# A change to a kernel

A Trainium2 kernel in raw Bass. Each change is traced through the code before it is run; then its result is given, and at the end why.

## The inputs

The reference program's inputs, by name, type and shape:

~~~text
x: float32 [32, 128, 128]
ctx_1024: float32 [32, 128, 128]
mask_1x1xSxS2_ik0: int32 [1, 1, 128, 128]
L0_attn_Wq: float32 [128, 128]
L0_attn_bq: float32 [128]
L0_attn_Wk: float32 [32, 128]
L0_attn_bk: float32 [32]
L0_attn_Wv: float32 [32, 128]
L0_attn_bv: float32 [32]
L0_attn_Wo: float32 [128, 128]
L0_attn_bo: float32 [128]
L0_xattn_w_q: float32 [128, 128]
L0_xattn_b_q: float32 [128]
L0_xattn_w_k: float32 [128, 128]
L0_xattn_b_k: float32 [128]
L0_xattn_w_v: float32 [128, 128]
L0_xattn_b_v: float32 [128]
L0_xattn_w_o: float32 [128, 128]
L0_xattn_b_o: float32 [128]
L0_ffn_sg_w: float32 [256, 128]
L0_ffn_su_w: float32 [256, 128]
L0_ffn_sd_w: float32 [128, 256]
L0_ffn_router_w: float32 [8, 128]
L0_ffn_routing_bias: float32 [8]
L0_ffn_wg: float32 [8, 256, 128]
L0_ffn_wu: float32 [8, 256, 128]
L0_ffn_wd: float32 [8, 128, 256]
L1_attn_Wq: float32 [1024, 128]
L1_attn_Wk: float32 [1024, 128]
L1_attn_Wv: float32 [1024, 128]
L1_attn_Wo: float32 [128, 1024]
L1_attn_rel_bias: float32 [32, 16]
L1_xattn_Wq: float32 [128, 128]
L1_xattn_bq: float32 [128]
L1_xattn_Wk: float32 [128, 128]
L1_xattn_bk: float32 [128]
L1_xattn_Wv: float32 [128, 128]
L1_xattn_bv: float32 [128]
L1_xattn_Wo: float32 [128, 128]
L1_xattn_bo: float32 [128]
L1_ffn_router_w: float32 [128, 8]
L1_ffn_w1: float32 [8, 128, 128]
L1_ffn_w2: float32 [8, 128, 128]
L1_ffn_shared_gate_up: float32 [128, 256]
L1_ffn_shared_down: float32 [128, 128]
L1_ffn_shared_gate_w: float32 [128, 1]
~~~

## The kernel

This version passes the check below. Parts that the changes do not touch are left out, as marked.

~~~python
from contextlib import ExitStack
from dataclasses import dataclass
from typing import Callable
import numpy as np
import concourse.bass as bass
from concourse import mybir
ALU = mybir.AluOpType
ACT = mybir.ActivationFunctionType
AX = mybir.AxisListType
F32 = mybir.dt.float32
F32R = mybir.dt.float32r
BF16 = mybir.dt.bfloat16
I32 = mybir.dt.int32
B, S, D = 32, 128, 128
# ... lines 15 to 34 left out
        self.reg, self.k = reg, k
    def batch(self, mul, add=0):
        if self.reg is None:
            return self.k * mul + add
        return self.reg * (self.STEPS * mul) + (self.k * mul + add)
    def group(self, mul, add=0):
# ... lines 41 to 43 left out
    def turn(self, mul, add=0, ahead=0):
# ... lines 45 to 49 left out
    def has(self, lo, hi):
        return self.reg is not None or lo <= self.k <= hi
def need(engine, semaphore, value):
    if isinstance(value, int) and value <= 0:
        return
    engine.wait_ge(semaphore, value)
# ... lines 56 to 102 left out
def joined_steps(engine, lead, lead_emit, emit, first, loops, last, handed=None, ask=0):
# ... lines 104 to 134 left out
        at = [n * i // self.PIECES for i in range(self.PIECES + 1)]
# ... lines 136 to 172 left out
        staging, _, halves, total, factor = self.folds[i]
# ... lines 174 to 182 left out
class Norm:
    SLOTS = 8
    def __init__(self, nc, ctx):
        def sb(label, shape):
            return ctx.enter_context(nc.sbuf_tensor(label, shape, F32))
# ... lines 188 to 201 left out
    def finish(self, nc, pool, slot, batch, n, var_ready, count, finished, step=None, moments=None, var_eps=None):
        ring, these, plain = slice(slot, slot + n), bass.ds(batch, n), slice(0, n)
# ... lines 204 to 211 left out
    def normalise(self, nc, out, x_sb, batch):
        one = bass.ds(batch, 1)
        return nc.vector.tensor_scalar(out, row(x_sb, batch), self.mean[:, one], self.rstd[:, one], ALU.subtract, ALU.mult)
# ... lines 215 to 218 left out
class Opening:
    PIECES = (0, 4, 8, 16, 24, 32)
    def __init__(self, nc, sem, ctx, a, x_sb, norm, ident, identb, by_rel):
        def sb(label, shape, dt=F32):
            return ctx.enter_context(nc.sbuf_tensor(f"load_{label}", shape, dt))
        self.a, self.x_sb, self.norm, self.ident, self.identb, self.by_rel = a, x_sb, norm, ident, identb, by_rel
# ... lines 225 to 240 left out
        these = self.batches(i)
# ... lines 242 to 253 left out
        ident, ident_step = self.ident, self.ident_step
# ... lines 255 to 262 left out
        these = self.batches(i)
# ... lines 264 to 287 left out
def head_attention(nc, sem, name, x_sb, norm, ident, identb, QK, layers, mask, scale, prepare, opening, make_lead, staging, make_follow, handed):
    with ExitStack() as ctx:
        tiles = ExitStack()
        def sb(label, shape, dt=F32):
            return tiles.enter_context(nc.sbuf_tensor(f"{name}_{label}", shape, dt))
        def psum(label, shape, dt=F32):
            return tiles.enter_context(nc.psum_tensor(f"{name}_{label}", shape, dt))
# ... lines 295 to 301 left out
        NL = len(layers)
        NB_ALL, NG_ALL = NL * B, NL * NG
# ... lines 304 to 307 left out
        xn = sb("xn", [S, G, D])
        xnT = [sb(f"xnT{p}", [D, GT]) for p in range(RING)]
# ... lines 310 to 325 left out
        masked = mask is not None
# ... lines 327 to 345 left out
        xnT_ready = sem("xnT_ready")
# ... lines 347 to 350 left out
        v_ready = sem("v_ready")
        split_step = sem("split_step")
# ... lines 353 to 375 left out
        N_SPLIT = 4 + masked
        SPLITS = N_SPLIT + 4
        FIRST, LAST = -2 * FA - 1, NB_ALL + 2
        LOOPS = [(i * B + 4, i * B + (20 if NL > 1 else 12)) for i in range(NL)]
        WORK, BULK = LOOPS[0][1], (-4, 4)
        EACH = 2 if NL > 1 else 1
# ... lines 382 to 388 stand in the diff
            engine.wait_ge(rstd_ready, norm.SLOTS // G + NG_ALL - NG + (group + 1) * MG // G)
        def over(engine):
            engine.wait_ge(x_done, NB_ALL)
        tiles.close()
        staging.close()
        follow = make_follow(ctx, normed, over, opening and opening.stats[:].rearrange("s b c -> s (b c)"))
# ... lines 395 to 417 left out
        def sp_program(sp):
# ... lines 419 to 436 left out
            def emit(t):
                if t.has(1 - MA, NB_ALL - MA):
# ... lines 439 to 442 left out
                    for half in range(HALVES):
                        at = half * BASE + ROWS
# ... lines 445 to 504 left out
                    def did(ins):
                        nonlocal a
                        a += 1
                        ins.then_inc(split_step, 1)
                        pool.wait_ge(split_step, t.group(SPLITS, FA * SPLITS + a))
                        apart(pool, t, turns_pool)
# ... lines 511 to 554 left out
        def dve_program(dve):
# ... lines 556 to 575 left out
            def normalise(t):
                need(dve, xnT_made, t.group(1, FA + 1))
                if layer_of(t, FA + 1) > 0:
                    dve.wait_ge(rstd_ready, t.group(1, FA + 2 - NG + norm.SLOTS // G))
                    apart(dve, t, turns_dve)
                elif lead is not None and t.reg is None and t.k <= 1:
                    dve.wait_ge(lead.rstd_ready, norm.SLOTS // G + (NG if t.k == 1 else t.k // G + FA + 2))
                elif opening is not None and t.reg is None and t.k < LOOPS[0][0]:
                    dve.wait_ge(opening.rstd_ready, 1 + opening.piece_of(min(t.k - FIRST + 1, B - 1) if t.k < LOOPS[0][0] - 2 else B - 1))
                for j in range(G):
                    last = norm.normalise(nc, xn[:, j, :], x_sb, t.group(G, (FA + 1 - layer_of(t, FA + 1) * NG) * G + j))
                last.then_inc(xn_ready, 1)
# ... lines 588 to 595 left out
            def emit(t):
# ... lines 597 to 614 left out
                if t.has(-MA, NB_ALL - MA - 1):
# ... lines 616 to 619 left out
                    nc.vector.tensor_tensor(shift[:, :, 1, :], neg_max[:], shift[:, :, 0, :], ALU.subtract).then_inc(shift_ready, 1)
                if t.has(2, NB_ALL + 1):
                    dve.wait_ge(x_done, t.batch(1, -1))
                    apart(dve, t, turns_dve)
                    norm.take_stats(nc, x_sb, (t.k - 2) % norm.SLOTS, t.batch(1, -2 - layer_at(t, -2) * B)).then_inc(stats_taken, 1)
# ... lines 625 to 630 left out
                if odd and t.has(3, NB_ALL + 1):
# ... lines 632 to 635 left out
                    for j in range(G):
                        last = norm.aggregate(nc, (t.k - 3 + j) % norm.SLOTS)
                    last.then_inc(moments_ready, 1)
# ... lines 639 to 649 stand in the diff
                if masked and t.reg is None and t.k == lead.join - 3:
                    read_masks()
            joined_steps(dve, lead, lead_emit, emit, FIRST, LOOPS, LAST, handed, 3)
            follow.dve(dve)
        def act_program(act):
# ... lines 655 to 657 left out
            def exp_unit(t, u):
# ... lines 659 to 661 left out
                nc.scalar.activation(E[:, half, heads.start:heads.stop, :], ps_exp[:, u % 2, :].rearrange("k (h q) -> k h q", h=HU), ACT.Exp,
                                     scale=scale).then_inc(exp_done, 1)
            def emit(t):
# ... lines 665 to 668 left out
                if nxt:
                    q = (t.k + MA - 1) % 2
                    act.wait_ge(shiftT_made, t.batch(1, MA))
                    need(act, shift_placed[q], t.group(32, 32))
                    nc.scalar.copy(shiftT[q][:], ps_shiftT).then_inc(shiftT_ready, 1)
                if prev:
# ... lines 675 to 681 stand in the diff
                if front:
                    act.wait_ge(xnT_made, t.group(1, FA + 1))
                    need(act, qk_made, t.group(1, FA + 1 - RING))
                    need(act, v_made, t.group(1, FA + 1 - RING))
                    nc.scalar.copy(xnT[slot(t, FA)][:], ps_xv[:, 0, :]).then_inc(xnT_ready, 1)
# ... lines 687 to 697 left out
                if t.k % 2 == 0 and t.has(-2 * VA, 2 * NG_ALL - 2 - 2 * VA):
# ... lines 699 to 702 left out
                    nc.scalar.copy(v_heads(V[slot(t, VA)])[:, :, :, 0:HD], ps_xv[:, 1, :].rearrange("s (j h d) -> s j h d", j=G, d=HD)).then_inc(v_ready, 1)
# ... lines 704 to 724 left out
                if t.reg is None:
                    if t.k == NB_ALL - 3:
                        act.wait_ge(prep_lo, SPLIT_PIECES + Prepare.PIECES)
# ... lines 728 to 735 stand in the diff
            if opening is not None:
                pe.wait_ge(opening.ident_step, 3)
# ... lines 738 to 740 left out
            def take_banks(t):
# ... lines 742 to 747 left out
                if t.k == 0:
                    pe.wait_ge(lead.pT_ready, B)
                    pe.wait_ge(lead.v_ready, NG)
# ... lines 751 to 753 left out
            def scores(t, u):
# ... lines 755 to 775 left out
                for i in range(HU):
                    if with_max:
                        rows, h = rows_of(max_half, ROWS), max_heads[i]
                        last_max = nc.tensor.matmul(ps_max[:, u % 2, i * S:(i + 1) * S], QK[q_of][rows, 0, h, max_of], QK[q_of][rows, 1, h, max_of],
                                                    start=not masked, stop=True, skip_group_check=masked)
                    if with_exp:
                        rows, h = rows_of(exp_half, ROWS + SHIFT), exp_heads[i]
# ... lines 783 to 788 left out
            def values(t, u):
# ... lines 790 to 795 left out
                for i, h in enumerate(heads):
                    at = half * HH + h
# ... lines 798 to 847 left out
            def emit(t):
# ... lines 849 to 872 left out
                if even and t.has(-2 * VA, 2 * NG_ALL - 2 - 2 * VA):
                    project_v(t)
                if prev:
                    turn_o(t)
# ... lines 877 to 887 stand in the diff
                lead.pe(t)
            joined_steps(pe, lead, lead_emit, emit, FIRST, LOOPS, LAST, handed)
            follow.pe(pe)
        return Program(sp_program, pool_program, dve_program, act_program, pe_program)
KVH, WD = 4, 64
FEAT = KVH * WD
# ... lines 894 to 916 left out
def shared_heads(nc, sem, name, x_sb, norm, ident, folded, bias, ctx, bank_scores, bank_pT_v, bank_o, bank_xy, bank_k, bank_q):
    def sb(label, shape, dt=F32, side="left"):
        return ctx.enter_context(nc.sbuf_tensor(f"{name}_{label}", shape, dt, side=side))
    wq, wk, wv, wo = folded
    xn = sb("xn", [S, G, D], side="right")
    xnT = [sb(f"xnT{p}", [D, GT], side="right") for p in range(RING)]
# ... lines 923 to 930 left out
    probs = sb("probs", [S, KVH, S])
# ... lines 932 to 941 left out
    qk_made, qk_ready, v_made, v_ready = sem("qk_made"), sem("qk_ready"), sem("v_made"), sem("v_ready")
# ... lines 943 to 947 left out
    FG, AHEAD, BEGUN = 3, 3, 16
    FIRST, LAST, LOOPS = -2 * FG - 1, B + 1, []
# ... lines 950 to 960 left out
    def normalise(t):
        need(dve, xT_made, t.group(1, FG + 1))
        for j in range(G):
            last = norm.normalise(nc, xn[:, j, :], x_sb, t.group(G, (FG + 1) * G + j))
        last.then_inc(xn_ready, 1)
# ... lines 966 to 1110 left out
MG = 4
NMG = B // MG
MT = MG * S
EXP = 8
SLOTS = 16
# ... lines 1116 to 1119 left out
class Turn(At):
    STEPS = 2
    def uses(self, mul, add=0):
        k = self.k // 2 + add
        return mul * k if self.reg is None else self.reg * mul + mul * k
# ... lines 1125 to 1133 left out
class Follow:
# ... lines 1135 to 1140 left out
    pool: Callable
    dve_front: Callable
    dve_logits: Callable
    dve_choose: Callable
    dve_combine: Callable
# ... lines 1146 to 1153 stand in the diff
    chunks = CHUNKS[layer]
    rows = EXP + layer
    C = len(chunks)
    n_up = sum(up for _, up in chunks)
    UPS = 3 if n_up == C else 1
    GATES = 2 if n_up == C else 3
    HB = 3 if n_up == C else 6
# ... lines 1161 to 1189 stand in the diff
    route_step, squashed, combined = sem("route_step"), sem("squashed"), sem("combined")
# ... lines 1191 to 1208 stand in the diff
    act_ready, weighted, hidden_ready = sem("act_ready"), sem("weighted"), sem("hidden_ready")
    hi_ready, lo_dve, lo_pool = sem("hi_ready"), sem("lo_dve"), sem("lo_pool")
# ... lines 1211 to 1216 left out
    AHEAD = GATES
    HEAD_ROWS = 2
    share_head, x_stored = sem("share_head"), sem("x_stored")
    FIRST, LAST, LOOP_FROM, LOOP_TO = -1, NMG + 1, 3, NMG - 1
    both = [c for c in range(C) if chunks[c][0] is not None and chunks[c][1]]
    up_at = {c: i for i, c in enumerate(c for c in range(C) if chunks[c][1])}
    lo_by_pool = [c for c in range(C) if not sigmoid_top2 and c % 2 == 0 and c < EXP]
    lo_by_dve = [c for c in range(C) if c not in lo_by_pool]
    EVAC_C, TURN_C = 1, 3
    EARLY = LAG // 2 if n_up == C else 2
    SECOND = {"logits": (0, 2), "squash": (0, 4), "find0": (0, 6), "mark0": (0, 8), "find1": (0, 9), "mark1": (0, 11), "write": (0, 12),
# ... lines 1228 to 1233 stand in the diff
        return slice(h * n // 2, (h + 1) * n // 2)
    def buffer(t, c, group=0):
        return ((t.k + group) * C + c) % HB
    def before(of, c):
        return sum(x <= c for x in of)
    def wait_lo(engine, t, c, group=0):
# ... lines 1240 to 1242 left out
    def as_group(tile):
        return tile.rearrange("f (b t) -> f b t", b=MG)
    def sp_start(sp):
        for dst, src in ((router, w["router"]), (router_bias, w["router_bias"]), (rank, w["rank"])):
            sp.dma_start(dst[:], src).then_inc(small_loaded, 16)
# ... lines 1248 to 1259 stand in the diff
                if both:
                    need(sp, weighted, t.batch(len(both)))
# ... lines 1262 to 1267 left out
            if is_last and t.has(1, NMG):
# ... lines 1269 to 1271 left out
                sp.dma_start(out[these].rearrange("b s d -> s b d"), x_sb[:, these, :]).then_inc(x_stored, 16)
# ... lines 1273 to 1275 left out
    def pool_front(pool, t):
        if t.k == -1:
            pool.sem_inc(xl_ready, 1)
# ... lines 1279 to 1285 stand in the diff
        def emit(t):
            for c, (row, up) in enumerate(chunks):
# ... lines 1288 to 1296 left out
                if c in both:
                    if c == both[0]:
                        if t.k == 0 and t.reg is None and row < HEAD_ROWS:
                            pool.wait_ge(share_head, 16)
                        else:
                            pool.wait_ge(share_loaded[t.k % 2], t.uses(16, 1))
                    if t.k == 0 and t.reg is None and row == HEAD_ROWS:
                        pool.wait_ge(share_loaded[0], 16)
                    pool.wait_ge(act_ready, t.batch(C, c + 1))
                    need(pool, hidden_ready, t.batch(C, c + 1 - 2))
                    nc.gpsimd.tensor_tensor(as_group(shared_out[c % 2][:]), as_group(act_out[b][:]), share[t.k % 2][:, row, :, :],
                                            ALU.mult).then_inc(weighted, 1)
                if c in lo_by_pool:
                    pool.wait_ge(hi_ready, t.batch(C, c + 1))
                    need(pool, down_done, t.batch(C, c + 1 - HB))
                    nc.gpsimd.tensor_tensor(hidden_lo[b][:], hidden[b][:], hidden_hi[b][:].bitcast(F32), ALU.subtract).then_inc(lo_pool, 1)
        pair_steps(pool, emit, FIRST, LOOP_FROM, LOOP_TO, LAST)
    def dve_front(dve, t):
        if t.has(-1, NMG - 2):
# ... lines 1316 to 1322 stand in the diff
        nonlocal step
        step += 1
        ins.then_inc(route_step, 1)
        nc.vector.wait_ge(route_step, step)
    def per_token(v):
        return v.unsqueeze(2).to_broadcast([S, B // 2, EXP])
# ... lines 1329 to 1342 stand in the diff
            did(nc.vector.reciprocal(gate, gate))
            did(nc.vector.tensor_reduce(total[:, these], probs[:, these], AX.X, ALU.add))
            did(nc.vector.reciprocal(total[:, these], total[:, these]))
            did(nc.vector.tensor_tensor(probs[:, these], probs[:, these], per_token(total[:, these]), ALU.mult))
    def route_find(dve, h, choice):
        these = half_of(h, B)
        source, top = (probs, others)[choice][:, these], best[:, choice, these]
        did(nc.vector.tensor_reduce(top, source, AX.X, ALU.max))
        did(nc.vector.tensor_tensor(hit[:, these], source, per_token(top), ALU.is_equal))
# ... lines 1352 to 1378 stand in the diff
    def dve_choose(dve):
        route_weigh(dve, 0)
        route_find(dve, 0, 0)
        route_mark(dve, 0, 0)
    def dve_combine(dve):
        route_find(dve, 0, 1)
        route_mark(dve, 0, 1)
# ... lines 1386 to 1391 stand in the diff
                dve.sem_inc(x_added, 1)
            if second(t, c, "find0"):
# ... lines 1394 to 1403 left out
        def make_hidden(t, c):
            row, up = chunks[c]
            b = buffer(t, c)
            if c >= HB:
                wait_lo(dve, t, c - HB)
            else:
                wait_lo(dve, t, c - HB + C, -1)
# ... lines 1411 to 1430 left out
        def take_lo(t, c, group=0):
# ... lines 1432 to 1464 left out
        pair_steps(dve, emit, FIRST, LOOP_FROM, LOOP_TO, LAST)
    def act_front(act, t):
        if t.k == -1:
            act.sem_inc(xnT_ready, 1)
            act.sem_inc(xh_ready, 1)
        if t.has(0, NMG - 1):
# ... lines 1471 to 1493 stand in the diff
        def squash(t, c):
            act.wait_ge(gate_made, t.batch(C, c + 1))
            need(act, hidden_ready, t.batch(C, c + 1 - HB))
            k = t.k * C + c
            nc.scalar.activation(act_out[k % HB][:], ps_gate[:, k % GATES, :], ACT.Silu).then_inc(act_ready, 1)
        def take_hi(t, c, group=0):
            b = buffer(t, c, group)
# ... lines 1501 to 1510 stand in the diff
            now, prev = t.has(0, NMG - 1), t.has(1, NMG)
            for c in range(C):
                if now and not (t.reg is None and t.k == 0 and c < AHEAD):
                    squash(t, c)
# ... lines 1515 to 1518 left out
                if prev and c == EVAC_C + LAG - 1:
                    act.wait_ge(down_done, t.batch(C, 0))
                    need(act, y_turned, t.batch(1, 0))
                    nc.scalar.copy(yT[:], ps_y[:, (t.k - 1) % 2, :]).then_inc(y_copied, 1)
                if second(t, c, "squash"):
                    route_squash(act, 1)
                if second(t, c, "keep"):
                    keep_combine(act, 1)
        pair_steps(act, emit, FIRST, LOOP_FROM, LOOP_TO, LAST)
    def pe_front(pe, t):
        if t.k == -1:
            pe.wait_ge(small_loaded, 48)
# ... lines 1531 to 1550 stand in the diff
        def three(out, hi, lo, rhs_hi, rhs_lo, start, stop):
            nc.tensor.matmul(out, hi, rhs_hi, start=start, stop=False, skip_group_check=True)
            nc.tensor.matmul(out, lo, rhs_hi, start=False, stop=False, skip_group_check=True)
            return nc.tensor.matmul(out, hi, rhs_lo, start=False, stop=stop, skip_group_check=True)
        def first_products(t, c, group):
            k = (t.k + group) * C + c
            tokens_hi, tokens_lo = (v[:, bass.ds(t.batch(MT, group * MT), MT)] for v in (xh, xl))
            need(pe, act_ready, t.batch(C, group * C + c + 1 - GATES))
            three(ps_gate[:, k % GATES, :], gate_hi[:, c, :], gate_lo[:, c, :], tokens_hi, tokens_lo, True, True).then_inc(gate_made, 1)
            if c in up_at:
                i = up_at[c]
                if n_up == C:
                    need(pe, hidden_ready, t.batch(C, group * C + c + 1 - UPS))
                else:
                    need(pe, hidden_ready, t.batch(C, (group - 1) * C + c + 1))
                three(ps_up[:, ((t.k + group) * n_up + i) % UPS, :], up_hi[:, i, :], up_lo[:, i, :], tokens_hi, tokens_lo, True, True).then_inc(up_made, 1)
        def last_product(t, c):
            b = buffer(t, c)
            if c == 0:
                need(pe, y_copied, t.batch(1, 0))
                if t.k == 0 and t.reg is None:
                    pe.wait_ge(xh_ready, NMG)
                if t.k == 1 and t.reg is None and n_up == C:
                    pe.wait_ge(cT_ready, 2)
            wait_lo(pe, t, c)
            three(ps_y[:, t.k % 2, :], down_hi[:, c, :], down_lo[:, c, :], hidden_hi[b][:], hidden_lo[b][:], c == 0, c == C - 1).then_inc(down_done, 1)
        def emit(t):
            now, prev = t.has(0, NMG - 1), t.has(1, NMG)
            for c in range(C):
                if c + LAG < C and now:
                    first_products(t, c + LAG, 0)
                if t.k == 0 and t.reg is None and c + LAG == C:
                    pe.wait_ge(xl_ready, NMG + 1)
# ... lines 1584 to 1587 left out
                if prev and c == TURN_C:
                    pe.wait_ge(y_copied, t.batch(1, 1))
                    need(pe, x_added, t.batch(1, 0))
                    for j in range(MG):
                        last = nc.tensor.transpose(ps_tok[:, j, :], yT[:, j * S:(j + 1) * S], ident[:])
                    last.then_inc(y_turned, 1)
# ... lines 1594 to 1616 stand in the diff
PER_HALF = (HALF_B * S * 2 + EXP * (W - 1)) // W
COUNTS = 16
F = 256
def sparse_experts(nc, sem, name, x_sb, norm, ident, QK, w, small, matrices, ctx, normed, over, blank, ahead):
    def sb(label, shape, dt=F32, stack=ctx):
        return stack.enter_context(nc.sbuf_tensor(f"{name}_{label}", shape, dt))
    def psum(label, shape):
        return ctx.enter_context(nc.psum_tensor(f"{name}_{label}", shape, F32))
    router, router_bias, rank = small
    gate_up_hi, gate_up_lo, down = matrices
    xh, xl = sb("xh", [D, B * S], F32R), sb("xl", [D, B * S], F32R)
    xnT = [sb(f"xnT{p}", [D, MT]) for p in range(2)]
    logits = sb("logits", [S, B, EXP])
    probs = sb("probs", [S, B, EXP])
    hit = sb("hit", [S, B, EXP])
    others = sb("others", [S, B, EXP])
    chosen = sb("chosen", [S, 2, B, EXP])
    total, place, best = sb("total", [S, B]), sb("place", [S, B]), sb("best", [S, 2, B])
    many = sb("many", [S, 2, HALF_B + 1, EXP], BF16)
    tables = sb("tables", [S, COUNTS + EXP * EXP + PER_HALF + S])
    before, ones = sb("before", [S, S], BF16), sb("ones", [S, S], BF16)
# ... lines 1638 to 1640 left out
    spare = [q[:, 0].rearrange("r h t -> r (h t)").bitcast(F32).rearrange("r (p c) -> r p c", p=2) for q in QK]
    xn = [spare[g // 2][:, g % 2].rearrange("s (a d) -> s a d", a=MG) for g in range(NMG)]
# ... lines 1643 to 1653 left out
    act_out = [sb(f"act_out{p}", [S, F]) for p in range(3)]
    hidden = [sb(f"hidden{p}", [S, F]) for p in range(3)]
# ... lines 1656 to 1667 left out
    ps_xT = psum("ps_xT", [D, 2, MT])
# ... lines 1669 to 1671 left out
    ps_y = [ps_y1, ps_y0]
    ps_logits = ps_y0[:].rearrange("s (b e) -> s b e", e=SLOTS)
    ps_where = [ps_xT[:, h, 0:(HALF_B + 1) * EXP].rearrange("s (b e) -> s b e", e=EXP) for h in range(2)]
    small_loaded, preset, blanked, cleared = sem("small_loaded"), sem("preset"), sem("blanked"), sem("cleared")
    xn_ready, xT_made, xnT_ready, xh_ready, xl_ready = sem("xn_ready"), sem("xT_made"), sem("xnT_ready"), sem("xh_ready"), sem("xl_ready")
    logits_made, route_step, squashed, marked = sem("logits_made"), sem("route_step"), sem("squashed"), sem("marked")
# ... lines 1678 to 1689 left out
    UNITS_ALL = B + ROUTED
    TURN_IN, LAG, TURN_H = 5, 3, 1
    FIRST, LAST = -LAG, UNITS_ALL
# ... lines 1693 to 1706 left out
    def half_of(u):
        return (u - SHARED) // PER_HALF
    def xT_of(u):
        n = u - SHARED
        return ps_xT[:, 0 if u >= ONE_TURN else n % 2, 0:W]
# ... lines 1712 to 1810 left out
    def did(ins):
        nonlocal step
        step += 1
        ins.then_inc(route_step, 1)
        nc.vector.wait_ge(route_step, step)
    def per_token(v):
        return v.unsqueeze(2).to_broadcast([S, HALF_B, EXP])
    def route_logits(dve, h):
        these = half(h, B)
# ... lines 1820 to 1823 left out
        these = half(h, B)
# ... lines 1825 to 1831 left out
        these = half(h, B)
        mark = chosen[:, choice, these]
# ... lines 1834 to 1839 left out
        these = half(h, B)
        nc.vector.tensor_tensor(many[:, h, 0:HALF_B, :], chosen[:, 0, these], chosen[:, 1, these], ALU.add).then_inc(marked, 1)
    def route_place(dve, h):
        these = half(h, B)
# ... lines 1844 to 1852 left out
        for choice in range(2):
# ... lines 1854 to 1857 left out
        these = half(h, B)
# ... lines 1859 to 1967 left out
        these = half(h, B)
# ... lines 1969 to 1974 left out
        def squash(u):
            act.wait_ge(first_done, u + 1)
            need(act, hidden_ready, u - 2)
            nc.scalar.activation(act_out[u % 3][:], ps_gu[:, u % 2, 0:F], ACT.Silu).then_inc(act_ready, 1)
# ... lines 1979 to 2032 left out
    def pe_rest(pe):
        over(pe)
        expert = {}
        def first_products(u):
            if routed(u):
                n = u - SHARED
                if n % PER_HALF == 0:
                    pe.wait_ge(mapped, n // PER_HALF + 1)
                expert[u] = pe.value_load(expert_of[0:1, half_of(u), n % PER_HALF:n % PER_HALF + 1], min_val=1, max_val=EXP)
                high, low = (m[:, bass.ds(expert[u] * 4, 4), :].rearrange("d a f -> d (a f)") for m in (gate_up_hi, gate_up_lo))
                pe.wait_ge(rl_ready, n + 1)
                x_hi, x_lo = rh[n % 3][:], rl[n % 3][:]
            else:
                high, low = (m[:, 0:4, :].rearrange("d a f -> d (a f)") for m in (gate_up_hi, gate_up_lo))
                b = batch_of(u)
                pe.wait_ge(xl_ready, 2 + b // MG)
                x_hi, x_lo = (v[:, b * S:(b + 1) * S] for v in (xh, xl))
            need(pe, hidden_ready, u - 1)
            out = ps_gu[:, u % 2, :]
            nc.tensor.matmul(out, x_hi, high, start=True, stop=False, skip_group_check=True)
            nc.tensor.matmul(out, x_hi, low, start=False, stop=False, skip_group_check=True)
            nc.tensor.matmul(out, x_lo, high, start=False, stop=True, skip_group_check=True).then_inc(first_done, 1)
# ... lines 2055 to 2060 left out
        def last_products(u):
# ... lines 2062 to 2066 left out
            for c in range(2):
                at = bass.ds(expert[u] * 2 + c, 1) if routed(u) else slice(c, c + 1)
# ... lines 2069 to 2081 left out
        def count(h):
            pe.wait_ge(marked, h + 1)
            pe.wait_ge(xh_ready, NMG + h)
            rows = many[:, h].rearrange("s b e -> s (b e)")
# ... lines 2086 to 2090 left out
        for u in range(FIRST, LAST + 1):
# ... lines 2092 to 2106 left out
            for front, at in enumerate(LEAD_FRONT):
                if u - at in (1, 3, 5):
                    ahead.lead.pe_early(front, (u - at) // 2)
        pe.wait_ge(last_done, UNITS_ALL)
        pe.wait_ge(y_out, UNITS_ALL)
# ... lines 2112 to 2118 stand in the diff
        def sb(stack, label, shape, dt=F32):
            return stack.enter_context(nc.sbuf_tensor(label, shape, dt))
        x_sb = sb(ctx, "x_sb", [S, B, D])
        norm = Norm(nc, ctx)
        ident, identb = sb(ctx, "ident", [D, D]), sb(ctx, "identb", [D, D], BF16)
        bias = sb(ctx, "bias", [S, 2, 2, S])
        QK = [sb(ctx, f"QK{p}", [D, 2, HH, GT], BF16) for p in range(RING)]
        sems, first_sems, ahead = Semaphores(nc), Semaphores(nc), Ahead()
        finished, handed = nc.alloc_semaphore("finished"), nc.alloc_semaphore("handed")
        def heads(sem, name, layers, mask, prepare, opening, make_lead, staging, make_follow):
            names = ("q", "k", "v", "o", "bq", "bk", "bv", "bo")
            return head_attention(nc, sem, name, x_sb, norm, ident, identb, QK, [({c: a[f"{layer}_{c}"] for c in names}, kv) for layer, kv in layers],
# ... lines 2131 to 2134 left out
        def matrices(stack, layer):
# ... lines 2136 to 2152 left out
            return [sb(stack, f"experts{layer}_{c}", [D, n]) for c, n in (("router", SLOTS), ("router_bias", SLOTS), ("rank", EXP))]
        def mixture(sem, layer, small, made):
            name = f"experts{layer}"
            def follow(stack, normed, over, blank):
# ... lines 2157 to 2162 left out
        with ExitStack() as shared:
            folded = [sb(shared, f"shared1_{c}", [D, FEAT]) for c in "qkvo"]
            with ExitStack() as first:
                made = matrices(first, 0)
                small = router_tiles(first, 0)
                with ExitStack() as staging:
# ... lines 2169 to 2171 left out
                    halves = sb(staging, "halves", [D, 2, FEAT])
# ... lines 2173 to 2175 left out
                    early = heads(first_sems.stage("heads0"), "heads0", (("self0", None), ("cross0", a["ctxT"])), None,
# ... lines 2177 to 2237 left out
def layout(i):
# ... lines 2239 to 2253 left out
        at = 0
# ... lines 2255 to 2268 left out
    F = f["w1"].shape[2]
# ... lines 2270 to 2296 left out
~~~

## The check

Each version is built for the chip and then run in the instruction-level simulator with its race detector on. The run must end, and the outputs must be finite and agree with the reference within bounds. A version can fail by a data race, a semaphore race, a deadlock, NaN or inf, wrong values, a read of memory that it has not written, or a refusal by the build. The simulator fills memory that was never written with NaN and refuses most reads of bytes that still belong to an earlier tile.

## Change 1, to the kernel above

~~~diff
--- before.py
+++ after.py
@@ -382,7 +382,10 @@
         LATE_LOAD = [WORK + 9 + 2 * i for i in range(4)] if NL > 1 else [WORK + 6, WORK + 7]
         LATE_SPLIT, FOLDS = (NB_ALL - 11, NB_ALL - 7) if NL > 1 else (WORK + 10, NB_ALL - 12)
         CLEAR = NB_ALL - CLEARS + 1
-        FRONTS = {NB_ALL - 4: (-1,), NB_ALL - 3: (0, 1), NB_ALL - 2: (2, 3), NB_ALL - 1: (4,), NB_ALL: (5,), NB_ALL + 2: (6,)}
+        FRONTS = {NB_ALL - 8: (-1,), NB_ALL - 7: (0,), NB_ALL - 6: (1,), NB_ALL - 5: (2,), NB_ALL - 4: (3,)} if masked else {
+                  NB_ALL - 4: (-1,), NB_ALL - 3: (0, 1), NB_ALL - 2: (2, 3)}
+        FRONTS |= {NB_ALL - 1: (4,), NB_ALL: (5,), NB_ALL + 2: (6,)}
+        ROUTE = NB_ALL - 3 if masked else NB_ALL - 1
         OPEN_POOL, OPEN_DVE = {1 - 2 * FA: 3, 3 - 2 * FA: 4}, {FIRST: 2, FIRST + 1: 3, FIRST + 2: 4}
         SPLIT_PIECES = prepare.n_early()
         def normed(engine, group):
@@ -639,11 +642,11 @@
                 if t.reg is None:
                     for j in FRONTS.get(t.k, ()):
                         follow.dve_front(dve, Turn(None, j))
-                    if t.k == NB_ALL - 1:
+                    if t.k == ROUTE:
                         follow.dve_logits(dve)
-                    if t.k == NB_ALL:
+                    if t.k == ROUTE + 1:
                         follow.dve_choose(dve)
-                    if t.k == NB_ALL + 1:
+                    if t.k == ROUTE + 2:
                         follow.dve_combine(dve)
             def lead_emit(t):
                 lead.dve(t)
@@ -675,7 +678,7 @@
                     act.wait_ge(pv_done, t.batch(UNITS, 0))
                     need(act, spread_turned, t.batch(1, -1))
                     nc.scalar.copy(oT_spread[:].rearrange("d u q -> d (u q)"), ps_pv[:, 0:2 * S]).then_inc(spread_ready, 1)
-                if t.reg is None and t.k == NB_ALL:
+                if t.reg is None and t.k == ROUTE + 1:
                     follow.act_route(act)
                 if now:
                     exp_unit(t, 1)
@@ -728,8 +731,12 @@
                         need(act, prep_fold, 3 * len(prepare.folds))
                         if prepare.by_rel is not None:
                             act.wait_ge(by_rel_stored, 16)
+                    if masked and t.k == NB_ALL - 7:
+                        act.wait_ge(split_step, SPLITS * NG_ALL)
                     for j in FRONTS.get(t.k, ()):
                         follow.act_front(act, Turn(None, j))
+                    if t.k == NB_ALL and follow.act_keep is not None:
+                        follow.act_keep(act)
             joined_steps(act, lead, lead and lead.act, emit, FIRST, LOOPS, LAST, handed)
             follow.act(act)
         def pe_program(pe):
@@ -877,11 +884,16 @@
                 if opening is not None and t.reg is None and t.k == FIRST + 6:
                     opening.multiply_table(nc, pe, ps_pv[:, 0:RELS])
                 if t.reg is None:
+                    if t.k == NB_ALL - 7:
+                        pe.wait_ge(v_ready, NG_ALL)
                     if t.k == NB_ALL - 3:
                         pe.wait_ge(max_taken, UNITS * NB_ALL)
-                        pe.wait_ge(v_ready, NG_ALL)
+                        if follow.pe_route is not None:
+                            follow.pe_route(pe)
                     for j in FRONTS.get(t.k, ()):
                         follow.pe_front(pe, Turn(None, j))
+                    if t.k == NB_ALL and follow.pe_turn is not None:
+                        follow.pe_turn(pe)
             def lead_emit(t):
                 if t.reg is None and t.k == lead.join + 2:
                     pe.wait_ge(xnT_ready, 1)
@@ -1146,8 +1158,11 @@
     dve: Callable
     act_front: Callable
     act_route: Callable
+    act_keep: Callable
     act: Callable
     pe_front: Callable
+    pe_route: Callable
+    pe_turn: Callable
     pe: Callable
 def experts(nc, sem, name, x_sb, norm, ident, QK, w, small, matrices, layer, out, ctx, normed, over):
     sigmoid_top2, is_last = layer == 0, layer == 1
@@ -1161,29 +1176,39 @@
     LAG = HB // 3 + 2
     def sb(label, shape, dt=F32, stack=ctx):
         return stack.enter_context(nc.sbuf_tensor(f"{name}_{label}", shape, dt))
+    gate_hi, gate_lo, up_hi, up_lo, down_hi, down_lo = matrices
+    cT_dram = nc.dram_tensor(f"{name}_cT_dram", (NMG, SLOTS, MG, S), F32).ap()
+    share = [sb(f"share{p}", [128, rows, MG, S]) for p in range(2)]
+    share_loaded = [sem(f"share_loaded{p}") for p in range(2)]
+    act_out = [sb(f"act_out{b}", [128, MT]) for b in range(HB)]
+    shared_out = [sb(f"shared_out{b}", [128, MT]) for b in range(2)]
+    hidden_lo = [sb(f"hidden_lo{b}", [128, MT], F32R) for b in range(HB)]
+    hidden_hi = [sb(f"hidden_hi{b}", [128, MT], F32R) for b in range(HB)]
+    yT = sb("yT", [D, MT])
+    below = sb("below", [S, 608])
     xh, xl = sb("xh", [D, B * S], F32R), sb("xl", [D, B * S], F32R)
+    hidden = [sb(f"hidden{b}", [128, MT]) for b in range(HB)]
     probs = sb("probs", [S, B, EXP])
     total = sb("total", [S, B])
     best = sb("best", [S, 2, B])
     place = sb("place", [S, B])
     hit = sb("hit", [S, B, EXP])
     others = sb("others", [S, B, EXP])
-    gate_hi, gate_lo, up_hi, up_lo, down_hi, down_lo = matrices
-    cT_dram = nc.dram_tensor(f"{name}_cT_dram", (NMG, SLOTS, MG, S), F32).ap()
-    share = [sb(f"share{p}", [128, rows, MG, S]) for p in range(2)]
-    share_loaded = [sem(f"share_loaded{p}") for p in range(2)]
+    first_half = sb("first_half", [S, 4, MT // 2])
     def load_share(sp, p, group):
         sp.dma_start(share[p][:].rearrange("f e b t -> f (e b t)").unsqueeze(1),
                      cT_dram[bass.ds(group, 1), 0:rows, :, :].rearrange("g e b t -> g (e b t)").partition_broadcast(128)
                      ).then_inc(share_loaded[p], 16)
     router, router_bias, rank = small
     spare = [q[:, 0].rearrange("r h t -> r (h t)").bitcast(F32).rearrange("r (p c) -> r p c", p=2) for q in QK]
-    xn = [spare[0][:, p].rearrange("s (a d) -> s a d", a=MG) for p in range(2)]
-    xnT = [spare[1][:, p] for p in range(2)]
-    combine = spare[2][:, 0].rearrange("s (g e b) -> s g e b", e=SLOTS, b=MG)
-    logits = spare[2][:, 1].rearrange("s (b e) -> s b e", e=SLOTS)
-    combineT = spare[3][:, 0].rearrange("p (q s) -> p q s", q=4)
-    chosen = spare[3][:, 1].rearrange("s (a b e) -> s a b e", a=2, e=EXP)
+    early = [h[:] for h in hidden]
+    xn = [(early[4 + g % 2] if g < NMG // 2 else spare[0][:, g % 2]).rearrange("s (a d) -> s a d", a=MG) for g in range(NMG)]
+    xnT = [early[g] if g < NMG // 2 else spare[1][:, g % 2] for g in range(NMG)]
+    halves = [[first_half[:, i] for i in range(4)], [spare[2 + i // 2][:, i % 2][:, 0:MT // 2] for i in range(4)]]
+    combine = [m[0].rearrange("s (g e b) -> s g e b", e=SLOTS, b=MG) for m in halves]
+    logits = [m[1].rearrange("s (b e) -> s b e", e=SLOTS) for m in halves]
+    combineT = [m[2].rearrange("p (q s) -> p q s", q=2) for m in halves]
+    chosen = [m[3].rearrange("s (a b e) -> s a b e", a=2, e=EXP) for m in halves]
     small_loaded, preset = sem("small_loaded"), sem("preset")
     xn_ready, xT_made, xnT_ready, xh_ready = sem("xn_ready"), sem("xT_made"), sem("xnT_ready"), sem("xh_ready")
     xl_ready, logits_made = sem("xl_ready"), sem("logits_made")
@@ -1191,18 +1216,12 @@
     cT_made, cT_ready, cT_stored = sem("cT_made"), sem("cT_ready"), sem("cT_stored")
     def psum(label, shape):
         return ctx.enter_context(nc.psum_tensor(f"{name}_{label}", shape, F32))
-    act_out = [sb(f"act_out{b}", [128, MT]) for b in range(HB)]
-    shared_out = [sb(f"shared_out{b}", [128, MT]) for b in range(2)]
-    hidden = [sb(f"hidden{b}", [128, MT]) for b in range(HB)]
-    hidden_hi = [sb(f"hidden_hi{b}", [128, MT], F32R) for b in range(HB)]
-    hidden_lo = [sb(f"hidden_lo{b}", [128, MT], F32R) for b in range(HB)]
-    yT = sb("yT", [D, MT])
     ps_tok = psum("ps_tok", [S, MG, D])
     ps_y = psum("ps_y", [D, 2, MT])
     ps_gate = psum("ps_gate", [128, GATES, MT])
     ps_up = psum("ps_up", [128, UPS, MT])
     ps_xT = ps_y
-    ps_cT = (ps_y[:, 1, :] if n_up == C else psum("ps_cT", [128, MT])[:]).rearrange("p (q s) -> p q s", q=4)
+    ps_cT = [at[:, 0:MT // 2].rearrange("p (q s) -> p q s", q=2) for at in (ps_y[:, 0, :], psum("ps_cT", [128, MT])[:])]
     ps_logits = ps_tok[:].rearrange("s a d -> s (a d)").rearrange("s (b e) -> s b e", e=SLOTS)
     turns_sp = sem("turns_sp")
     gate_made, up_made = sem("gate_made"), sem("up_made")
@@ -1228,6 +1247,8 @@
               "turn": (0, 14), "keep": (0, 15)} if sigmoid_top2 else {
               "logits": (0, 2), "squash": (0, 4), "find0": (0, 7), "mark0": (1, 0), "find1": (1, 2), "mark1": (1, 4), "write": (1, 5),
               "turn": (1, 7), "keep": (1, 8)}
+    def xT_of(group):
+        return ps_xT[:, 1 if group < NMG // 2 else group % 2, :]
     def second(t, c, stage):
         return t.reg is None and (t.k, c) == SECOND[stage]
     def half_of(h, n):
@@ -1248,12 +1269,13 @@
     def sp_rest(sp):
         def store_combine(h):
             sp.wait_ge(cT_ready, h + 1)
-            sp.dma_start(cT_dram.rearrange("(q a) e b t -> (a e b) q t", a=2)[:, half_of(h, 4), :], combineT[:, half_of(h, 4), :]).then_inc(cT_stored, 16)
+            sp.dma_start(cT_dram.rearrange("(q a) e b t -> (a e b) q t", a=2)[:, half_of(h, 4), :], combineT[h]).then_inc(cT_stored, 16)
             sp.wait_ge(cT_stored, 16 * (h + 1))
         store_combine(0)
         for these, semaphore in ((slice(0, HEAD_ROWS), share_head), (slice(HEAD_ROWS, rows), share_loaded[0])):
             sp.dma_start(share[0][:, these].rearrange("f e b t -> f (e b t)").unsqueeze(1),
                          cT_dram[0:1, these, :, :].rearrange("g e b t -> g (e b t)").partition_broadcast(128)).then_inc(semaphore, 16)
+        over(sp)
         def emit(t):
             if t.has(0, NMG - 2):
                 p = (t.k + 1) % 2
@@ -1279,7 +1301,7 @@
         if t.has(0, NMG - 1):
             pool.wait_ge(xh_ready, t.batch(1, 2))
             tokens = bass.ds(t.batch(MT), MT)
-            nc.gpsimd.tensor_tensor(xl[:, tokens], xnT[t.k % 2], xh[:, tokens].bitcast(F32), ALU.subtract).then_inc(xl_ready, 1)
+            nc.gpsimd.tensor_tensor(xl[:, tokens], xnT[t.k], xh[:, tokens].bitcast(F32), ALU.subtract).then_inc(xl_ready, 1)
     def pool_rest(pool):
         pool_front(pool, Turn(None, NMG - 1))
         over(pool)
@@ -1316,7 +1338,7 @@
             normed(dve, t.k + 1)
             need(dve, xT_made, t.batch(1, 0))
             for j in range(MG):
-                last = norm.normalise(nc, xn[(t.k + 1) % 2][:, j, :], x_sb, t.batch(MG, MG + j))
+                last = norm.normalise(nc, xn[t.k + 1][:, j, :], x_sb, t.batch(MG, MG + j))
             last.then_inc(xn_ready, 1)
     step = 0
     def did(ins):
@@ -1329,14 +1351,11 @@
     def route_logits(dve, h):
         these = half_of(h, B)
         dve.wait_ge(logits_made, 1 + (h + 1) * NMG // 2)
-        did(nc.vector.tensor_tensor(logits[:, these], ps_logits[:, these], router_bias[:].unsqueeze(1).to_broadcast([S, B // 2, SLOTS]), ALU.add))
-        if sigmoid_top2:
-            dve.sem_inc(squashed, 1)
-        else:
-            did(nc.vector.tensor_reduce(total[:, these], logits[:, these, 0:EXP], AX.X, ALU.max))
-            nc.vector.tensor_tensor(others[:, these], logits[:, these, 0:EXP], per_token(total[:, these]), ALU.subtract).then_inc(squashed, 1)
+        did(nc.vector.tensor_tensor(logits[h], ps_logits[:, these], router_bias[:].unsqueeze(1).to_broadcast([S, B // 2, SLOTS]), ALU.add))
+        did(nc.vector.tensor_reduce(total[:, these], logits[h][:, :, 0:EXP], AX.X, ALU.max))
+        nc.vector.tensor_tensor(others[:, these], logits[h][:, :, 0:EXP], per_token(total[:, these]), ALU.subtract).then_inc(squashed, 1)
     def route_weigh(dve, h):
-        these, gate = half_of(h, B), combine[:, half_of(h, NMG), EXP, :]
+        these, gate = half_of(h, B), combine[h][:, :, EXP, :]
         dve.wait_ge(squashed, 2 * h + 2)
         if not sigmoid_top2:
             did(nc.vector.tensor_scalar(gate, gate, 1.0, None, ALU.add))
@@ -1352,27 +1371,21 @@
         did(nc.vector.tensor_tensor(hit[:, these], hit[:, these], rank[:].unsqueeze(1).to_broadcast([S, B // 2, EXP]), ALU.mult))
     def route_mark(dve, h, choice):
         these = half_of(h, B)
-        mark = chosen[:, choice, these]
+        mark = chosen[h][:, choice]
         did(nc.vector.tensor_reduce(place[:, these], hit[:, these], AX.X, ALU.max))
         did(nc.vector.tensor_tensor(mark, hit[:, these], per_token(place[:, these]), ALU.is_equal))
         if choice == 0:
             did(nc.vector.tensor_tensor(others[:, these], probs[:, these], mark, ALU.subtract))
             did(nc.vector.tensor_tensor(others[:, these], others[:, these], mark, ALU.subtract))
     def route_write(dve, h):
-        these, groups = half_of(h, B), half_of(h, NMG)
-        by_expert = combine[:, groups, 0:EXP, :].rearrange("s g e b -> s g b e")
+        these = half_of(h, B)
+        by_expert = combine[h][:, :, 0:EXP, :].rearrange("s g e b -> s g b e")
         weight = probs[:, these].rearrange("s (g b) e -> s g b e", b=MG)
-        did(nc.vector.tensor_tensor(hit[:, these], chosen[:, 0, these], chosen[:, 1, these], ALU.add))
-        if sigmoid_top2:
-            did(nc.vector.tensor_tensor(probs[:, these], probs[:, these], hit[:, these], ALU.mult))
-            did(nc.vector.tensor_tensor(total[:, these], best[:, 0, these], best[:, 1, these], ALU.add))
-            did(nc.vector.reciprocal(total[:, these], total[:, these]))
-            factor = total[:, these].rearrange("s (g b) -> s g b", b=MG).unsqueeze(3).to_broadcast([S, NMG // 2, MG, EXP])
-        else:
-            factor = hit[:, these].rearrange("s (g b) e -> s g b e", b=MG)
+        did(nc.vector.tensor_tensor(hit[:, these], chosen[h][:, 0], chosen[h][:, 1], ALU.add))
+        factor = hit[:, these].rearrange("s (g b) e -> s g b e", b=MG)
         nc.vector.tensor_tensor(by_expert, weight, factor, ALU.mult).then_inc(combined, 1)
     def dve_logits(dve):
-        nc.vector.memset(combine, 0.0).then_inc(preset, 1)
+        nc.vector.memset(combine[0], 0.0).then_inc(preset, 1)
         dve.wait_ge(preset, 1)
         dve.wait_ge(small_loaded, 48)
         route_logits(dve, 0)
@@ -1386,6 +1399,8 @@
         route_write(dve, 0)
     def dve_rest(dve):
         over(dve)
+        nc.vector.memset(combine[1], 0.0).then_inc(preset, 1)
+        dve.wait_ge(preset, 2)
         def route_second(t, c):
             if second(t, c, "logits"):
                 route_logits(dve, 1)
@@ -1471,23 +1486,22 @@
             act.wait_ge(xT_made, t.batch(1, 1))
             need(act, logits_made, t.batch(1, 0))
             need(act, xl_ready, t.batch(1, 0))
-            nc.scalar.copy(xnT[t.k % 2], ps_xT[:, t.k % 2, :]).then_inc(xnT_ready, 1)
-            nc.scalar.copy(xh[:, bass.ds(t.batch(MT), MT)], ps_xT[:, t.k % 2, :]).then_inc(xh_ready, 1)
+            nc.scalar.copy(xnT[t.k], xT_of(t.k)).then_inc(xnT_ready, 1)
+            nc.scalar.copy(xh[:, bass.ds(t.batch(MT), MT)], xT_of(t.k)).then_inc(xh_ready, 1)
     def route_squash(act, h):
         these = half_of(h, B)
-        act.wait_ge(preset, 1)
+        act.wait_ge(preset, h + 1)
         act.wait_ge(squashed, 2 * h + 1)
-        if sigmoid_top2:
-            nc.scalar.activation(probs[:, these], logits[:, these, 0:EXP], ACT.Sigmoid).then_inc(squashed, 1)
-        else:
-            nc.scalar.activation(probs[:, these], others[:, these], ACT.Exp)
-            nc.scalar.activation(combine[:, half_of(h, NMG), EXP, :], logits[:, these, EXP].rearrange("s (g b) -> s g b", b=MG), ACT.Exp,
-                                 scale=-1.0).then_inc(squashed, 1)
+        nc.scalar.activation(probs[:, these], others[:, these], ACT.Exp)
+        nc.scalar.activation(combine[h][:, :, EXP, :], logits[h][:, :, EXP].rearrange("s (g b) -> s g b", b=MG), ACT.Exp,
+                             scale=-1.0).then_inc(squashed, 1)
     def keep_combine(act, h):
         act.wait_ge(cT_made, h + 1)
-        nc.scalar.copy(combineT[:, half_of(h, 4), :], ps_cT[:, half_of(h, 4), :]).then_inc(cT_ready, 1)
+        nc.scalar.copy(combineT[h], ps_cT[h]).then_inc(cT_ready, 1)
     def act_route(act):
         route_squash(act, 0)
+    def act_keep(act):
+        keep_combine(act, 0)
     def act_rest(act):
         over(act)
         act.sem_inc(y_copied, 1)
@@ -1501,10 +1515,7 @@
             act.wait_ge(hidden_ready, t.batch(C, group * C + c + 1))
             need(act, down_done, t.batch(C, group * C + c + 1 - HB))
             nc.scalar.copy(hidden_hi[b][:], hidden[b][:]).then_inc(hi_ready, 1)
-        for c in range(EARLY):
-            squash(Turn(None, 0), c)
-        keep_combine(act, 0)
-        for c in range(EARLY, AHEAD):
+        for c in range(AHEAD):
             squash(Turn(None, 0), c)
         act_front(act, Turn(None, NMG - 1))
         def emit(t):
@@ -1531,20 +1542,33 @@
             pe.sem_inc(logits_made, 1)
         if t.has(0, NMG - 1):
             pe.wait_ge(xn_ready, t.batch(1, 1))
-            need(pe, xh_ready, t.batch(1, 0))
-            if t.k == NMG - 1:
+            need(pe, xh_ready, t.k + 1 if t.k < NMG // 2 else t.k)
+            if t.k == NMG // 2 + 2:
                 pe.wait_ge(cT_ready, 1)
             for j in range(MG):
-                last = nc.tensor.transpose(ps_xT[:, t.k % 2, j * S:(j + 1) * S], xn[t.k % 2][:, j, :], ident[:])
+                last = nc.tensor.transpose(xT_of(t.k)[:, j * S:(j + 1) * S], xn[t.k][:, j, :], ident[:])
             last.then_inc(xT_made, 1)
-        if t.has(1, NMG):
-            pe.wait_ge(xnT_ready, t.batch(1, 1))
+        if t.has(NMG // 2 + 1, NMG):
             if t.k == NMG // 2 + 1:
                 pe.wait_ge(squashed, 1)
-            for j in range(MG):
-                last = nc.tensor.matmul(ps_logits[:, bass.ds(t.batch(MG, j - MG), 1), :].rearrange("s a e -> s (a e)"),
-                                        xnT[(t.k - 1) % 2][:, j * S:(j + 1) * S], router[:], start=True, stop=True)
-            last.then_inc(logits_made, 1)
+            pe_logits(pe, t.k - 1)
+    def pe_logits(pe, group):
+        pe.wait_ge(xnT_ready, group + 2)
+        for j in range(MG):
+            last = nc.tensor.matmul(ps_logits[:, group * MG + j, :], xnT[group][:, j * S:(j + 1) * S], router[:], start=True, stop=True)
+        last.then_inc(logits_made, 1)
+    def turn_combine(pe, h):
+        pe.wait_ge(combined, h + 1)
+        if h == 0:
+            pe.wait_ge(xh_ready, NMG // 2 + 2)
+        for q in range(2):
+            last = nc.tensor.transpose(ps_cT[h][:, q, :], combine[h][:, 2 * q:2 * q + 2].rearrange("s g e b -> s (g e b)"), ident[:])
+        last.then_inc(cT_made, 1)
+    def pe_route(pe):
+        for group in range(NMG // 2):
+            pe_logits(pe, group)
+    def pe_turn(pe):
+        turn_combine(pe, 0)
     def pe_rest(pe):
         over(pe)
         pe.sem_inc(y_turned, 1)
@@ -1594,23 +1618,14 @@
                 if t.k == 0 and t.reg is None and c == 1:
                     pe_front(pe, Turn(None, NMG))
                 if second(t, c, "turn"):
-                    turn_combine(1)
-        def turn_combine(h):
-            pe.wait_ge(combined, h + 1)
-            for q in (2 * h, 2 * h + 1):
-                last = nc.tensor.transpose(ps_cT[:, q, :], combine[:, 2 * q:2 * q + 2].rearrange("s g e b -> s (g e b)"), ident[:])
-            last.then_inc(cT_made, 1)
+                    turn_combine(pe, 1)
         pe.wait_ge(xl_ready, 2)
-        for c in range(EARLY):
-            first_products(Turn(None, FIRST), c, 1)
-        pe.wait_ge(xh_ready, NMG - 1)
-        turn_combine(0)
-        for c in range(EARLY, LAG):
+        for c in range(LAG):
             first_products(Turn(None, FIRST), c, 1)
         pe_front(pe, Turn(None, NMG - 1))
         pair_steps(pe, emit, FIRST + 1, LOOP_FROM, LOOP_TO, LAST)
     return Follow(sp_start, None, None, sp_rest, None, pool_front, pool_rest, dve_front, dve_logits, dve_choose, dve_combine, dve_rest,
-                  act_front, act_route, act_rest, pe_front, pe_rest)
+                  act_front, act_route, act_keep, act_rest, pe_front, pe_route, pe_turn, pe_rest)
 W = S
 HALF_B = B // 2
 CLEARS = 13
@@ -2112,7 +2127,7 @@
         for k in range(LEAD_ALONE, ahead.steps().stop):
             ahead.lead.pe(At(None, k))
     return Follow(sp_start, sp_clear, sp_tables, sp_rest, pool_blank, pool_front, pool_rest, dve_front, dve_logits, dve_choose, dve_combine, dve_rest,
-                  act_front, act_route, act_rest, pe_front, pe_rest)
+                  act_front, act_route, None, act_rest, pe_front, None, None, pe_rest)
 def decoder(nc, a, out):
     scale = HD ** -0.5
     with ExitStack() as ctx:
~~~

### Trace

1. The hunks in order.
 - FRONTS/ROUTE: masked heads run fronts -1..3 at steps NB_ALL-8..NB_ALL-4. Unmasked heads keep the old table.
 - DVE: logits/choose/combine move to ROUTE, +1, +2.
 - ACT: `act_route` at ROUTE+1; a new `split_step` wait at NB_ALL-7; `act_keep` at NB_ALL.
 - PE: `v_ready` wait at NB_ALL-7; `pe_route` at NB_ALL-3 after `max_taken`; `pe_turn` at NB_ALL.
 - Follow: three new fields.
 - `experts` tiles: reordered; `below` and `first_half` added; xn/xnT of groups 0..3 now lie in `hidden`; combine, logits, combineT and chosen are split per half.
 - PSUM: `ps_cT` becomes bank 0 of `ps_y` for half 0 and its own bank for half 1. `xT_of` picks bank 1 for groups 0..3, else group % 2.
 - sp: `combineT[h]`, and `over(sp)`.
 - pool, dve and act fronts: index by group. Route functions: per-half tiles, sigmoid branch gone. `preset` reaches 2.
 - pe_front: logits split out into `pe_logits`, and `turn_combine` shared. The sparse Follow gets None fields.

2. Unmasked heads. The merged table is -4:(-1), -3:(0,1), -2:(2,3), -1:(4), 0:(5), +2:(6), equal to the old one. ROUTE = NB_ALL-1 gives the old steps. None fields are guarded by `is not None`. Positional count of the new tuple: sp_start, None, None, sp_rest, None, pool_front, pool_rest, four dve, dve_rest, act_front, act_route, act_keep, act_rest, pe_front, pe_route, pe_turn, pe_rest, in field order. This closes.

3. PSUM. With n_up != C: ps_tok 1, ps_y 2, ps_gate 3, ps_up 1, ps_cT 1, total 8 banks of 8. With n_up == C it would be 1+2+2+3+1 = 9. `early[4 + g % 2]` needs HB = 6, so the new code is meant for n_up != C; CHUNKS is left out. The SBUF total cannot be formed because the matrices and attention tiles are left out.

4. Bank reuse of `xT_of`. Is group 1's transpose over unread data of group 0? PE needs `xh_ready` k+1 = 2: one sem_inc plus group 0's copy, which is ACT's second read of the bank. Group 4 goes to bank 0, last held by attention and passed after `max_taken`. Group 5 in bank 1 needs 5, that is groups 0..3 copied. `turn_combine(0)` in bank 0 waits for NMG//2+2 = 6, groups 0..4. Group 6 in bank 0 waits for `xh_ready` 6 and `cT_ready` 1. The order holds.

5. xn reuse. DVE at front k writes group k+1. Front 1 writes group 2 into early[4], last group 0. `need(dve, xT_made, 1)` is group 0's transpose. Front 3 writes group 4 into spare[0][:,0] at NB_ALL-4, the step at which the old front -1 wrote it. Closed by `xT_made` and that step.

6. `normed`. Front 3 at local step B-4 = 28 needs batches to 19. Stats of batch k-2 = 26 have been taken by then, so DVE does not wait on its own later work.

7. `logits_made`, by value. The increments are `pe.sem_inc(logits_made, 1)` at front -1, and one per group in `pe_logits`. Groups 0..3 come only through `pe_route`, at the end of PE step NB_ALL-3. In the old code `pe_front` made the logits of group k-1 at front k, so groups 0, 1 and 2 came with fronts 1, 2 and 3. The new guard is `if t.has(NMG // 2 + 1, NMG)`, that is k >= 5, so fronts 1..4 make none.

8. Who waits for these early? `act_front` keeps the context line `need(act, logits_made, t.batch(1, 0))`. It guarded the two-deep xnT ring, which groups 0..3 no longer use. With `Turn(None, j)`, batch(1, 0) = j.
 - j = 0: `need` skips it.
 - j = 1, step NB_ALL-6: value 1, met by the sem_inc.
 - j = 2, step NB_ALL-5: value 2. The semaphore stands at 1 until PE reaches `pe_route` at NB_ALL-3.
 - j = 3, step NB_ALL-4: value 3, likewise.

9. Can PE reach the end of step NB_ALL-3 while ACT stands at the end of step NB_ALL-5? ACT's emit in steps NB_ALL-4 and NB_ALL-3 holds the exp units, the `shiftT` copy for a later batch, and the copy of `ps_pv` into `oT_spread` with `spread_ready`. Batches run to NB_ALL-1, so both steps carry real work. `ps_exp` has two slots (`u % 2`), freed only by ACT's exps. PE's `values` consume E, which ACT writes; `turn_spread` turns `oT_spread`, which ACT fills. The PE wait lines inside `scores`, `values` and `turn_o` are left out. Yet `pv_done` for ACT and `spread_turned` show the exchange is per batch, and the passing code must order PE reads of E and spread behind ACT. PE could run ahead by at most the two slots of exp, not through two whole steps with their value products.

10. Could another path raise `logits_made`? Fronts 5 and 6 run on PE later than NB_ALL-3. The only other calls are in `pe_rest`. The front -1 block is printed and holds one sem_inc. PE also executes its stream in order, so `pe_route` cannot overtake the value products before it. Before this step PE waits `max_taken` UNITS * NB_ALL; DVE's maxima do not help, since the blocked party is ACT. The cycle is: ACT front 2 waits for PE `pe_route`; PE steps NB_ALL-4 and NB_ALL-3 wait for ACT exp and spread copies, which stand behind front 2 on ACT's queue. The Trainium skill states that ScalarE's queue is strict FIFO (PSUM page), so the later exps cannot pass the wait.

11. Remaining places. `xl_ready` at front 2 needs 2: sem_inc plus group 0; the pool schedule is left out. `xnT[6]` over group 4 needs `logits_made` 6, correct. Routing: `logits_made` 5 in `route_logits(0)` equals 1+4. `preset` is 1 then 2, matching h+1. `over(sp)` precedes the steady loads. What lies under `hidden` and `first_half` among the attention tiles is left out, so a race there can be neither shown nor excluded.

12. Weighing. The wait of step 8 is unmet on every schedule and falls at NB_ALL-5, before routing. An overlay race at NB_ALL-8 is only possible. The forecast is a hang between ScalarE and TensorE over `logits_made`.

Verdict before the run: it deadlocks (chance of passing: 7 in 100).

### Result

The version deadlocked.

~~~text
DeadlockException: Deadlock detected!
simulate(): machine quiescent with 47 timeline(s) still parked — deadlock:
  core 0 I-1415: parked on SemWait { wait: SyncWait { sync_type: semaphore, id: 140, ant_name: Some("cross1_shiftT_ready"), wait_mode: sem_ge_imm, wait_value: Some(31), wait_reg: None }, receive_overhead_ns: 0 }
  core 0 I-14270: parked on SemWait { wait: SyncWait { sync_type: semaphore, id: 167, ant_name: Some("experts1_logits_made"), wait_mode: sem_ge_imm, wait_value: Some(2), wait_reg: None }, receive_overhead_ns: 4 }
  core 0 I-27830: parked on SemWait { wait: SyncWait { sync_type: semaphore, id: 144, ant_name: Some("cross1_exp_done"), wait_mode: sem_ge_imm, wait_value: Some(113), wait_reg: None }, receive_overhead_ns: 29 }
~~~

## Trying a fix

Step 8 names this wait: `experts1_logits_made` at least 2 is `act_front`'s wait for group 2. The unmet `cross1_shiftT_ready` 31 and `cross1_exp_done` 113 count later ScalarE copies and exps, as in step 10. Of 47 parked timelines, three are shown. Groups below `NMG // 2` need no ring guard.

~~~diff
--- before.py
+++ after.py
@@ -1485,5 +1485,6 @@
         if t.has(0, NMG - 1):
             act.wait_ge(xT_made, t.batch(1, 1))
-            need(act, logits_made, t.batch(1, 0))
+            if t.k >= NMG // 2:
+                need(act, logits_made, t.batch(1, 0))
             need(act, xl_ready, t.batch(1, 0))
             nc.scalar.copy(xnT[t.k], xT_of(t.k)).then_inc(xnT_ready, 1)
~~~

Groups 0 to 3 have their own `xnT` tiles, so ScalarE no longer waits for `pe_route`. Fronts 4 and 5 ask for 4 and 5, which `pe_route` supplies; front 6 asks for 6, group 4's logits. Front 5 still orders the `hidden` overlay before the first expert activations. The remaining risks are overlays of attention tiles, PSUM banks entered at NB_ALL-7, and left-out waits near routing. They leave real doubt. Chance of passing: 70 in 100.

The patched version passed the check.

The run confirms that with `act_front` free of the wait for groups 0 to 3 the check runs to its end, on a version not run on a chip. The patch cures the fault and gives up no part of the change. Groups 4 and 5 also enter `spare[1]` slots that no earlier group has used, so for the ring their waits are more than needed. The run does not test whether front 5's wait is what orders the `hidden` overlay.

## Why change 1 failed

A ring guard is owed only where a tile is written again, and the producer of its count must not depend on work that stands behind the wait in the waiting queue. Here the `xnT` list in the code settles the first part, and the skill's strict FIFO for ScalarE, with TensorE's need for the later exps and copies before `pe_route`, the second. Before the change, front k's wait needed the logits of group k-2, which `pe_front` had made in front k-1. A chip would hang as well (not run).

The trace in hindsight. Steps 7 and 8 decided it and hold, and step 10 closed the cycle. Step 9 rested on left-out PE waits inside `scores`, `values` and `turn_o`; the parked waits agree with its conclusion that work stalls behind ACT. What lies under `hidden` and `first_half` among the attention tiles, left open in step 11, raised no complaint in the patched version, which lays the tiles out the same way. The trace named no second definite fault.

To carry over. When a producer is moved to a later step, recompute every wait on its semaphore by value and step, including waits that guard a buffer ring which the same change has widened. A leftover guard on an in-order engine can block the work that the producer itself waits for.
